# A change to a kernel

A Trainium2 kernel in raw Bass. Each change is traced through the code before it is run; then its result is given, and at the end why.

## The inputs

The reference program's inputs, by name, type and shape:

~~~text
L0_attn_input_embeddings: float32 [8, 256, 128]
L0_attn_token_ids: int32 [2, 256]
L0_attn_w_qkv: float32 [384, 128]
L0_attn_b_qkv: float32 [384]
L0_attn_w_out: float32 [128, 128]
L0_attn_b_out: float32 [128]
L0_ffn_fc1_A: float32 [32, 128, 64]
L0_ffn_fc1_B: float32 [32, 64, 512]
L0_ffn_fc2_A: float32 [32, 512, 64]
L0_ffn_fc2_B: float32 [32, 64, 128]
L0_ffn_fc1_logits: float32 [32]
L0_ffn_fc2_logits: float32 [32]
~~~

## The kernel

This version passes the check below. Parts that the changes do not touch are left out, as marked.

~~~python
from contextlib import ExitStack
import concourse.bass as bass
from concourse import mybir
F32 = mybir.dt.float32
F32R = mybir.dt.float32r
BF16 = mybir.dt.bfloat16
ALU = mybir.AluOpType
ACT = mybir.ActivationFunctionType
AX = mybir.AxisListType
P = 128
B, S, D = 8, 256, 128
H, HD = 16, 8
WIN = 16
HALO = WIN // 2
QB = 32
KW = QB + WIN
NQ = 4
BLOCKS = S // QB
NWIN = BLOCKS + 1
XW = NWIN * QB
TILES = S // P
F = 512
FI = F // P
NP, R = 32, 64
CH = NP * R // P
PAIR = 2
RING = 16
UNDER_WAY = 3
PAIRS = 2 * CH // PAIR
WARM = 8
KK = P // R
LAST = ((0, 1), (2,), (3,))
GT = 4
GROUPS = B * TILES // GT
EPS = 1e-5
SCALE = float(HD) ** -0.5
FIRST_CHUNKS = 3
SPLIT_PAIRS = [i for i in range(7, PAIRS) if i % 2]
HALVES = 4
C_BQKV, C_QM, C_LG, C_END = 0, 3, 7, 7 + 2 * NP
W_V, W_BAND, W_PICK, W_END = 0, D, D + 3 * KW, 2 * D + 3 * KW
def block_kernel(nc, x, xt, w_qk_t, small, v_masks, late, weights, out):
    x_v = x.rearrange("b (t p) d -> p (b t) d", p=P)
    out_v = out.rearrange("b (t p) d -> p (b t) d", p=P)
    weights_v = weights.rearrange("(c p) f -> p c f", p=P)
    with ExitStack() as ctx:
        def sb(name, shape, dt=F32):
            return ctx.enter_context(nc.sbuf_tensor(name, shape, dt))
        def sem(name):
            return ctx.enter_context(nc.semaphore(name))
        small_sb = sb("small_sb", [P, C_END])
        bqkv = small_sb[:, C_BQKV:C_QM]
        qm = small_sb[:, C_QM:C_LG]
        lg = small_sb[:, C_LG:C_END].rearrange("p (n k) -> p n k", n=2)
        v_masks_sb = sb("v_masks_sb", [P, W_END])
        wvT = v_masks_sb[:, W_V:W_BAND]
        band_f = v_masks_sb[:, W_BAND:W_PICK].rearrange("p (n k) -> p n k", n=3)
        pick_f = v_masks_sb[:, W_PICK:W_END]
# ... lines 59 to 63 left out
        pick_bf = sb("pick_bf", [P, P], BF16)
        band_bf = sb("band_bf", [P, BLOCKS, KW], BF16)
        bqm = sb("bqm", [P, NQ])
        row_bias = sb("row_bias", [P, D])
        xT = sb("xT", [P, B, XW])
        qx = sb("qx", [P, BLOCKS, NQ, QB])
        kx = sb("kx", [P, S + WIN])
        v_sb = sb("v_sb", [P, NWIN, NQ * HD])
        vx = sb("vx", [P, 2, NWIN, NQ, NQ, HD + 1])
        top = sb("top", [P, NQ, BLOCKS])
        pr = sb("pr", [P, NQ, BLOCKS, 2 * QB])
        pT = sb("pT", [P, 2, NQ, BLOCKS, 2, QB])
        rden = sb("rden", [P, BLOCKS * NQ])
        cx = sb("cx", [P, BLOCKS, NQ * HD])
        cT = sb("cT", [P, BLOCKS, QB])
        z = sb("z", [P, TILES, D])
        stats = sb("stats", [P, TILES, 6])
        mv = sb("mv", [P, TILES, 2])
        rstd = sb("rstd", [P, TILES])
        xr = sb("xr", [P, B * TILES, D])
# ... lines 84 to 86 left out
        lmax = sb("lmax", [P, 2])
        lsh = sb("lsh", [P, 2, NP])
        lexp = sb("lexp", [P, 2, NP])
        lsum = sb("lsum", [P, 2])
        linv = sb("linv", [P, 2])
        wcol = sb("wcol", [P, 2 * CH])
        parts = sb("parts", [P, RING, D + F])
        narw = sb("narw", [P, HALVES, D])
        narh = sb("narh", [P, HALVES, D], F32R)
        narl = sb("narl", [P, HALVES, D], F32R)
        widh = sb("widh", [P, HALVES, F], F32R)
        widl = sb("widl", [P, HALVES, F], F32R)
        w1h = sb("w1h", [P, F], F32R)
        w1l = sb("w1l", [P, F], F32R)
# ... lines 101 to 112 left out
        halfc = sb("halfc", [P, GT])
        ps = ctx.enter_context(nc.psum_tensor("ps", [P, 8, 512], F32))
        s_ps = ps[:, 0:NQ, 0:BLOCKS * KW]
        v_ps = ps[:, 5, 0:XW]
        y_ps = ps[:, 5, 0:S]
        xt_ps = ps[:, 4, 0:S]
        cx_ps = ps[:, 6, 0:BLOCKS * NQ * (HD + 1)]
        w_ps = ps[:, 7, :]
        w2_ps = ps[:, 7, :]
        h_ps = [ps[:, i, :] for i in range(FI)]
        ff_ps = ps[:, 6, :]
        fl_ps = [ps[:, 4 + t, 0:D] for t in range(GT)]
        def q_ps(b):
            return ps[:, 6, 0:S] if b == 1 else ps[:, 4, 0:S]
        q0_ps = [ps[:, 4, 0:S // 2], ps[:, 3, 0:S // 2]]
        def k_ps(b):
            return ps[:, 7, 0:S] if b == 0 else ps[:, 6, S:2 * S] if b == 1 else ps[:, 4, S:2 * S]
        wqk_loaded = sem("wqk_loaded")
        small_loaded = sem("small_loaded")
        v_masks_loaded = sem("v_masks_loaded")
        late_loaded = sem("late_loaded")
# ... lines 134 to 138 left out
        warmed = sem("warmed")
        xT_cleared = sem("xT_cleared")
        kx_cleared = sem("kx_cleared")
        pr_cleared = sem("pr_cleared")
        vx_cleared = sem("vx_cleared")
        vx_ones = sem("vx_ones")
        consts_made = sem("consts_made")
        masks_made = sem("masks_made")
# ... lines 147 to 151 left out
        wcol_made = sem("wcol_made")
        nar_scaled = sem("nar_scaled")
# ... lines 154 to 157 left out
        v_ready = sem("v_ready")
        v_turned = sem("v_turned")
        v_placed = sem("v_placed")
# ... lines 161 to 170 left out
        z_added = sem("z_added")
# ... lines 172 to 178 left out
        x1T_copied = sem("x1T_copied")
        x1T_split = sem("x1T_split")
        wide_high = sem("wide_high")
        narrow_weighted = sem("narrow_weighted")
        narrow_high = sem("narrow_high")
        wide_low = sem("wide_low")
        narrow_low = sem("narrow_low")
# ... lines 186 to 203 left out
        block = ctx.enter_context(nc.Block())
        def chunk_in(eng, c):
            eng.wait_ge(chunk_loaded[c % UNDER_WAY], 16 * (c // UNDER_WAY + 1))
        split = [c for i in SPLIT_PAIRS for c in range(i * PAIR, (i + 1) * PAIR)]
        @block.sync
        def _(sp):
            sp.dma_start(wqkT[:, :, :], w_qk_t.rearrange("d (n m) -> d n m", n=2)).then_inc(wqk_loaded, 16)
            sp.dma_start(small_sb[:, :], small).then_inc(small_loaded, 16)
            sp.dma_start(v_masks_sb[:, :], v_masks).then_inc(v_masks_loaded, 16)
            def load_xT(b):
                sp.dma_start(xT[:, b, HALO:HALO + S], xt[:, b, :]).then_inc(xT_loaded[b], 16)
            def load_xr(b):
                ts = slice(b * TILES, (b + 1) * TILES)
                sp.dma_start(xr[:, ts, :], x_v[:, ts, :]).then_inc(xr_loaded[b], 16)
            def load_chunk(c):
                if c >= UNDER_WAY:
                    sp.wait_ge(chunk_loaded[c % UNDER_WAY], 16 * (c // UNDER_WAY))
                if c >= RING:
                    sp.wait_ge(chunk_done, c - RING + 1)
                sp.dma_start(parts[:, c % RING, :], weights_v[:, c, :]).then_inc(chunk_loaded[c % UNDER_WAY], 16)
            load_xT(1)
            sp.wait_ge(xT_loaded[0], 16)
            load_chunk(0)
            load_chunk(1)
            load_xT(2)
            load_chunk(2)
            load_xr(0)
            for c in range(3, 2 * CH):
                load_chunk(c)
                if c % 4 == 0 and c // 4 + 2 < B:
                    load_xT(c // 4 + 2)
                if c % 4 == 3 and c // 4 + 1 < B:
                    load_xr(c // 4 + 1)
            for g in range(GROUPS - 1):
                if g < GROUPS - 2:
                    sp.wait_ge(yo_made, GT * (g + 1))
                else:
                    sp.wait_ge(yo_scaled, 1)
                sp.dma_start(out_v[:, g * GT:(g + 1) * GT, :], yo[:, g % 2, :, :]).then_inc(stored[g % 2], 16)
            g = GROUPS - 1
            for tiles in LAST:
                a, e = tiles[0], tiles[-1] + 1
                sp.wait_ge(yo_made, GT * (g - 1) + e)
                sp.dma_start(out_v[:, g * GT + a:g * GT + e, :], yo[:, g % 2, a:e, :]).then_inc(stored[g % 2], 16)
            sp.wait_ge(stored[0], 16 * GROUPS // 2)
            sp.wait_ge(stored[1], 16 * (GROUPS // 2 - 1 + len(LAST)))
        @block.tensor
        def _(pe):
            done_chunks = [0]
            def project(b):
                if b == 0:
                    pe.wait_ge(wqk_loaded, 16)
                elif b >= 2:
                    pe.wait_ge(qk_placed, (NQ + 1) * (b if b > 2 else 1))
                pe.wait_ge(xT_loaded[b], 16)
                if b >= 5:
                    pe.wait_ge(x1T_split, b - 4)
                xb = xT[:, b, HALO:HALO + S]
                if b == 0:
                    for n in range(2):
                        mm = pe.matmul(q0_ps[n], wqkT[:, 0, :], xb[:, n * S // 2:(n + 1) * S // 2],
                                       start=True, stop=True)
                    mm.then_inc(qk_ready, 1)
                else:
                    pe.matmul(q_ps(b), wqkT[:, 0, :], xb, start=True, stop=True).then_inc(qk_ready, 1)
                pe.matmul(k_ps(b), wqkT[:, 1, :], xb, start=True, stop=True).then_inc(qk_ready, 1)
            def values(b):
                if b == 0:
                    pe.wait_ge(v_masks_loaded, 16)
                    pe.wait_ge(xT_cleared, 2)
                if b >= 1:
                    pe.wait_ge(v_turned, b)
                if b >= 2:
                    pe.wait_ge(z_added, b - 1)
                pe.matmul(v_ps, wvT, xT[:, b, :], start=True, stop=True).then_inc(v_ready, 1)
            def scores(b):
                if b == 0:
                    pe.wait_ge(masks_made, 4)
                    pe.wait_ge(kx_cleared, 1)
                else:
                    pe.wait_ge(shifted, 2 * b)
                pe.wait_ge(qk_placed, (NQ + 1) * (b + 1))
                if b == 0:
                    pe.wait_ge(q0_placed, NQ)
                for j in range(NQ):
                    r = slice(QB * j, QB * (j + 1))
                    pe.matmul(s_ps[:, j, :], pick_bf[r, :], band_bf[r, :, :], start=True, stop=False,
                              skip_group_check=True)
                for m in range(BLOCKS):
                    for j in range(NQ):
                        r = slice(QB * j, QB * (j + 1))
                        mm = pe.matmul(s_ps[:, j, m * KW:(m + 1) * KW], qx[r, m, :, :], kx[r, m * QB:m * QB + KW],
                                       start=False, stop=(m == BLOCKS - 1), skip_group_check=True)
                        if m == BLOCKS - 1 and j % 2 == 1:
                            mm.then_inc(scored, 1)
            def attend(b, half):
                if half == 0:
                    pe.wait_ge(p_turned, 2 * (b + 1))
                    pe.wait_ge(v_placed, NQ * (b + 1))
                    if b == 0:
                        pe.wait_ge(vx_ones, 2 * NQ)
                    else:
                        pe.wait_ge(normalised, b)
                for m in range(half * BLOCKS // 2, (half + 1) * BLOCKS // 2):
                    for j in range(NQ):
                        o = cx_ps[QB * j:QB * (j + 1), m * NQ * (HD + 1):(m + 1) * NQ * (HD + 1)]
                        for w in range(2):
                            mm = pe.matmul(o, pT[:, b % 2, j, m, w, :], vx[:, b % 2, m + w, j, :, :],
                                           start=(w == 0), stop=(w == 1))
                if half == 1:
                    mm.then_inc(attended, 1)
            def project_out(b):
                if b > 0:
                    pe.wait_ge(z_added, b)
                pe.wait_ge(v_turned, min(b + 2, B))
                pe.wait_ge(cx_turned, b + 1)
                for t in range(TILES):
                    mm = pe.matmul(y_ps[:, t * D:(t + 1) * D], cT[:, t * GT:(t + 1) * GT, :],
                                   woutT[:, :], start=True, stop=True)
                mm.then_inc(y_ready, 1)
            def turn_x1(b):
                if b > 0:
                    pe.wait_ge(x1T_split, b)
                pe.wait_ge(qk_placed, (NQ + 1) * min(b + 5, B))
                pe.wait_ge(x1_made, b + 1)
                for t in range(TILES):
                    mm = pe.transpose(xt_ps[:, t * P:(t + 1) * P], x1[:, b * TILES + t, :], ident[:, :])
                mm.then_inc(x1_turned, 1)
            def compose(count):
                for c in range(done_chunks[0], done_chunks[0] + count):
# ... lines 334 to 336 left out
                    if c in split:
# ... lines 338 to 340 left out
                        pe.wait_ge(narrow_low, k + 1)
                        pe.matmul(w_ps, narh[:, n, :], widh[:, n, :], start=start, stop=False, skip_group_check=True)
                        pe.matmul(w_ps, narh[:, n, :], widl[:, n, :], start=False, stop=False, skip_group_check=True)
                        mm = pe.matmul(w_ps, narl[:, n, :], widh[:, n, :], start=False, stop=stop,
                                       skip_group_check=True)
                    else:
                        i = c // PAIR
                        pe.wait_ge(nar_scaled, i + 1 - sum(p < i for p in SPLIT_PAIRS))
                        mm = pe.matmul(w_ps, parts[:, c % RING, 0:D], parts[:, c % RING, D:], start=start, stop=stop,
                                       skip_group_check=True)
                    mm.then_inc(chunk_done, 1)
                done_chunks[0] += count
            def ff_in(g, i):
                f = slice(i * P, (i + 1) * P)
                tokens = slice(g * GT * P, (g + 1) * GT * P)
                pe.wait_ge(x1T_split, 2 * (g + 1))
                if g > 0:
                    pe.wait_ge(h_done, FI * (g - 1) + i + 1)
                pe.matmul(h_ps[i], w1h[:, f], x1h[:, tokens], start=True, stop=False)
                pe.matmul(h_ps[i], w1h[:, f], x1l[:, tokens], start=False, stop=False)
                pe.matmul(h_ps[i], w1l[:, f], x1h[:, tokens], start=False, stop=True).then_inc(h_ready, 1)
            def ff_out(g, i):
                pe.wait_ge(h_done, FI * g + i + 1)
                for t in range(GT):
                    mm = pe.matmul(ff_ps[:, t * D:(t + 1) * D], hT[:, i, t * P:(t + 1) * P], w2[:, i, :],
                                   start=(i == 0 and t == 0), stop=(i == FI - 1), skip_group_check=True)
                return mm
            def ff_tile(g, t, i):
                pe.wait_ge(h_done, FI * g + i + 1)
                return pe.matmul(fl_ps[t], hT[:, i, t * P:(t + 1) * P], w2[:, i, :],
                                 start=(i == 0), stop=(i == FI - 1))
# ... lines 372 to 383 left out
            pe.matmul(ps[:, 6, 0:D], bqkv[:, 2:3].broadcast_to([P, P]), woutT[:, :],
                      start=True, stop=True).then_inc(rowb_ready, 1)
            for b in range(B - 1):
                scores(b + 1)
# ... lines 388 to 416 left out
            for i in range(FI):
                mm = pe.transpose(w2_ps[:, i * D:(i + 1) * D], w2t[:, i * P:(i + 1) * P], ident[:, :])
            mm.then_inc(w2_ready, 1)
            ff_in(1, 1)
            project_out(b)
# ... lines 422 to 431 left out
            for g in range(1, GROUPS - 1):
                pe.wait_ge(zz_made, g)
                for i in range(FI):
                    mm = ff_out(g, i)
                mm.then_inc(ff_ready, 1)
                for i in range(FI):
                    ff_in(g + 1, i)
# ... lines 439 to 453 left out
        def _(act):
            act.dma_start(xT[:, 0, HALO:HALO + S], xt[:, 0, :]).then_inc(xT_loaded[0], 16)
            act.dma_start(late_sb[:, :], late).then_inc(late_loaded, 16)
            act.wait_ge(warm_made, 1)
            act.activation(warm[:, :], warm_in[:, 0:1], ACT.Exp).then_inc(warmed, 1)
            def place_q(b):
                act.wait_ge(qk_ready, 2 * b + 2 if b > 0 else 1)
                if b > 0:
                    act.wait_ge(scored, 2 * b)
                if b == 0:
                    for u in range(NQ):
                        act.activation(qx[:, 0:BLOCKS // 2, u, :], q0_ps[0].rearrange("p (m q) -> p m q", q=QB),
                                       ACT.Identity, bias=bqm[:, u:u + 1],
                                       scale=qm[:, u:u + 1]).then_inc(qk_placed, 1)
                    return
                for u in range(NQ):
                    act.activation(qx[:, :, u, :], q_ps(b).rearrange("p (m q) -> p m q", q=QB), ACT.Identity,
                                   bias=bqm[:, u:u + 1],
                                   scale=qm[:, u:u + 1]).then_inc(qk_placed, 1)
            def place_k(b):
                act.wait_ge(qk_ready, 2 * (b + 1))
                act.activation(kx[:, HALO:HALO + S], k_ps(b), ACT.Identity,
                               bias=bqkv[:, 1:2]).then_inc(qk_placed, 1)
            def place_v(b):
                act.wait_ge(v_turned, b + 1)
                for u in range(NQ):
                    r = slice(QB * u, QB * (u + 1))
                    act.activation(vx[r, b % 2, :, :, u, 0:HD], v_sb[r, :, :].rearrange("p m (j d) -> p m j d", j=NQ),
                                   ACT.Copy).then_inc(v_placed, 1)
            def exponentials(b, n):
                act.wait_ge(shifted, 2 * b + n + 1)
                p = pr[:, 2 * n:2 * n + 2, :, 0:KW].rearrange("p c m k -> p (c m) k")
                act.activation(p, p, ACT.Exp).then_inc(exp_done, 1)
            def round_chunk(k):
                c, n = split[k], k % HALVES
                chunk_in(act, c)
                act.wait_ge(wcol_made, 1)
                if k >= HALVES:
                    act.wait_ge(chunk_done, split[k - HALVES] + 1)
                act.activation(widh[:, n, :], parts[:, c % RING, D:], ACT.Copy).then_inc(wide_high, 1)
                act.activation(narw[:, n, :], parts[:, c % RING, 0:D], ACT.Identity,
                               scale=wcol[:, c:c + 1]).then_inc(narrow_weighted, 1)
                act.wait_ge(narrow_weighted, k + 1)
                act.activation(narh[:, n, :], narw[:, n, :], ACT.Copy).then_inc(narrow_high, 1)
            def copy_x1T(b):
                act.wait_ge(x1_turned, b + 1)
                act.activation(x1h[:, b * S:(b + 1) * S], xt_ps, ACT.Copy).then_inc(x1T_copied, 1)
            def gelu(g, i):
                act.wait_ge(h_ready, FI * g + i + 1)
                if g > 0:
                    act.wait_ge(ff_ready, g)
                act.activation(hT[:, i, :], h_ps[i], ACT.Gelu_apprx_tanh).then_inc(h_done, 1)
# ... lines 506 to 508 left out
            act.activation(lexp[:, :, :], lsh[:, :, :], ACT.Exp).then_inc(lg_exp, 1)
            act.wait_ge(vx_cleared, 2)
            place_v(0)
            act.wait_ge(kx_cleared, 1)
            for b in range(-1, B - 1):
# ... lines 514 to 528 left out
                if b == 2:
                    act.wait_ge(chunk_done, CH)
                    act.activation(w1h[:, :], w_ps, ACT.Copy).then_inc(w1_copied, 1)
                if b >= 0:
                    place_v(b + 1)
            act.wait_ge(chunk_done, 2 * CH)
            act.activation(w2t[:, :], w_ps, ACT.Copy).then_inc(w2t_copied, 1)
            gelu(0, 0)
            gelu(0, 1)
# ... lines 538 to 540 left out
            act.wait_ge(w2_ready, 1)
            act.activation(w2[:, :, :].rearrange("p i d -> p (i d)"), w2_ps, ACT.Copy).then_inc(w2_copied, 1)
            copy_x1T(B - 2)
            gelu(1, 0)
# ... lines 545 to 550 left out
                    gelu(g, i)
        @block.vector
        def _(dve):
            dve.memset(warm_in[:, :], 0.0).then_inc(warm_made, 1)
            dve.memset(xT[:, :, 0:HALO], 0.0).then_inc(xT_cleared, 1)
            dve.memset(xT[:, :, HALO + S:], 0.0).then_inc(xT_cleared, 1)
            dve.memset(kx[:, :], 0.0).then_inc(kx_cleared, 1)
            dve.memset(pr[:, :, :, KW:].rearrange("p c m k -> p (c m) k"), 0.0).then_inc(pr_cleared, 1)
            dve.wait_ge(vx_cleared, 2)
            for n in range(2):
                for u in range(NQ):
                    dve.memset(vx[QB * u:QB * (u + 1), n, :, :, u, HD], 1.0).then_inc(vx_ones, 1)
            dve.wait_ge(small_loaded, 16)
            dve.tensor_scalar(bqm[:, :], qm, bqkv[:, 0:1], None, ALU.mult).then_inc(bqm_made, 1)
            dve.tensor_reduce(lmax[:, :], lg, AX.X, ALU.max).then_inc(lg_step, 1)
            dve.wait_ge(lg_step, 1)
            dve.tensor_tensor(lsh[:, :, :], lg, lmax[:, :].unsqueeze(2).broadcast_to([P, 2, NP]),
                              ALU.subtract).then_inc(lg_step, 1)
            dve.wait_ge(qk_ready, 1)
            dve.wait_ge(bqm_made, 1)
            for u in range(NQ):
                dve.tensor_scalar(qx[:, BLOCKS // 2:, u, :], q0_ps[1].rearrange("p (m q) -> p m q", q=QB),
                                  qm[:, u:u + 1], bqm[:, u:u + 1], ALU.mult, ALU.add).then_inc(q0_placed, 1)
            dve.wait_ge(qk_ready, 2)
            dve.wait_ge(kx_cleared, 1)
            dve.tensor_scalar(kx[:, HALO:HALO + S], k_ps(0), bqkv[:, 1:2], None, ALU.add).then_inc(qk_placed, 1)
            dve.wait_ge(v_ready, 1)
            dve.transpose(v_sb[:, :, :].rearrange("p m c -> p (m c)"), v_ps).then_inc(v_turned, 1)
            dve.wait_ge(lg_exp, 1)
            dve.tensor_reduce(lsum[:, :], lexp[:, :, :], AX.X, ALU.add).then_inc(lg_step, 1)
            dve.wait_ge(lg_step, 3)
            dve.reciprocal(linv[:, :], lsum[:, :]).then_inc(lg_step, 1)
            dve.wait_ge(lg_step, 4)
            dve.tensor_tensor(wcol[:, :].rearrange("p (n c) -> p n c", n=2), lexp[:, :, 0:CH],
                              linv[:, :].unsqueeze(2).broadcast_to([P, 2, CH]), ALU.mult).then_inc(wcol_made, 1)
            dve.wait_ge(pr_cleared, 1)
            def shift(b, n):
                s4 = s_ps[:, 2 * n:2 * n + 2, :].rearrange("p c (m k) -> p c m k", k=KW)
                t3 = top[:, 2 * n:2 * n + 2, :]
                dve.wait_ge(scored, 2 * b + n + 1)
                dve.tensor_reduce(t3, s4, AX.X, ALU.max).then_inc(max_found, 1)
                dve.wait_ge(max_found, 2 * b + n + 1)
                dve.tensor_tensor(pr[:, 2 * n:2 * n + 2, :, 0:KW], s4,
                                  t3.unsqueeze(3).broadcast_to([P, 2, BLOCKS, KW]),
                                  ALU.subtract).then_inc(shifted, 1)
            def turn_p(b, n):
                dve.wait_ge(exp_done, 2 * b + n + 1)
                dve.transpose(pT[:, b % 2, 2 * n:2 * n + 2, :, :, :].rearrange("p c m w q -> p (c m w q)"),
                              pr[:, 2 * n:2 * n + 2, :, :].rearrange("p c m k -> p (c m k)")).then_inc(p_turned, 1)
            def turn_v(b):
                dve.wait_ge(v_ready, b + 1)
                if b > 0:
                    dve.wait_ge(v_placed, NQ * b)
                dve.transpose(v_sb[:, :, :].rearrange("p m c -> p (m c)"), v_ps).then_inc(v_turned, 1)
            def normalise(b):
                c3 = cx_ps.rearrange("p (g e) -> p g e", e=HD + 1)
                dve.wait_ge(attended, b + 1)
                dve.reciprocal(rden[:, :], c3[:, :, HD]).then_inc(den_inverted, 1)
                dve.wait_ge(den_inverted, b + 1)
                dve.tensor_tensor(cx[:, :, :].rearrange("p m (u d) -> p (m u) d", u=NQ), c3[:, :, 0:HD],
                                  rden[:, :].unsqueeze(2).broadcast_to([P, BLOCKS * NQ, HD]),
                                  ALU.mult).then_inc(normalised, 1)
                dve.wait_ge(normalised, b + 1)
                if b > 0:
                    dve.wait_ge(y_ready, b)
                dve.transpose(cT[:, :, :].rearrange("p m q -> p (m q)"),
                              cx[:, :, :].rearrange("p m e -> p (m e)")).then_inc(cx_turned, 1)
            def add_residual(b):
                dve.wait_ge(y_ready, b + 1)
                dve.wait_ge(x_biased, b + 1)
                if b > 0:
                    dve.wait_ge(x1_centred, b)
                dve.tensor_tensor(z[:, :, :], y_ps.rearrange("p (t d) -> p t d", t=TILES),
                                  xr[:, b * TILES:(b + 1) * TILES, :], ALU.add).then_inc(z_added, 1)
                dve.wait_ge(z_added, b + 1)
                for t in range(TILES):
                    dve.bn_stats(stats[:, t, :], z[:, t, :]).then_inc(stats_made, 1)
            def moments(b):
                dve.wait_ge(stats_made, TILES * (b + 1))
                for t in range(TILES):
                    dve.bn_aggr(mv[:, t, :], stats[:, t, :]).then_inc(mv_made, 1)
            def split_x1T(b):
                dve.wait_ge(x1T_copied, b + 1)
                s_ = slice(b * S, (b + 1) * S)
                dve.tensor_tensor(x1l[:, s_], xt_ps, x1h[:, s_], ALU.subtract).then_inc(x1T_split, 1)
            def add_eps(g, a, e):
                dve.wait_ge(mv2_made, GT * g + e)
                dve.tensor_scalar(veps2[:, g % 2, a:e], mv2[:, g % 2, a:e, 1], EPS, None,
                                  ALU.add).then_inc(var2_eps, 1)
            def second_norm(g):
                n = g % 2
                dve.wait_ge(ff_ready, g + 1)
                dve.tensor_tensor(zz[:, n, :, :], ff_ps.rearrange("p (t d) -> p t d", t=GT),
                                  x1[:, g * GT:(g + 1) * GT, :], ALU.add).then_inc(zz_made, 1)
                dve.wait_ge(zz_made, g + 1)
                for t in range(GT):
                    dve.bn_stats(stats2[:, n, t, :], zz[:, n, t, :]).then_inc(stats2_made, 1)
                dve.wait_ge(stats2_made, GT * (g + 1))
                for t in range(GT):
                    dve.bn_aggr(mv2[:, n, t, :], stats2[:, n, t, :]).then_inc(mv2_made, 1)
                add_eps(g, 0, GT)
            def finish(g):
                second_norm(g)
                dve.wait_ge(rstd2_made, g + 1)
                for t in range(GT):
                    scale_tile(g, t)
            def scale_tile(g, t):
                n = g % 2
                dve.tensor_scalar(yo[:, n, t, :], zz[:, n, t, :], mv2[:, n, t, 0:1], rstd2[:, n, t:t + 1],
                                  ALU.subtract, ALU.mult).then_inc(yo_made, 1)
            for b in range(-1, B - 1):
# ... lines 662 to 675 left out
                if b == -1:
                    dve.wait_ge(rowb_ready, 1)
                    dve.tensor_tensor(row_bias[:, :], ps[:, 6, 0:D], bout, ALU.add).then_inc(rowb_made, 1)
                if b >= 1:
                    moments(b - 1)
# ... lines 681 to 712 left out
                    scale_tile(g, t)
        @block.gpsimd
        def _(pool):
            pool.memset(vx[:, 0, :, :, :, :], 0.0).then_inc(vx_cleared, 1)
            pool.memset(vx[:, 1, :, :, :, :], 0.0).then_inc(vx_cleared, 1)
            pool.memset(epsc[:, :], EPS).then_inc(consts_made, 1)
            pool.memset(halfc[:, :], -0.5).then_inc(consts_made, 1)
            pool.wait_ge(v_masks_loaded, 16)
            pool.tensor_copy(band_bf[:, 0, :], band_f[:, 0, :]).then_inc(masks_made, 1)
            pool.tensor_copy(band_bf[:, 1:BLOCKS - 1, :],
                             band_f[:, 1:2, :].broadcast_to([P, BLOCKS - 2, KW])).then_inc(masks_made, 1)
            pool.tensor_copy(band_bf[:, BLOCKS - 1, :], band_f[:, 2, :]).then_inc(masks_made, 1)
            pool.tensor_copy(pick_bf[:, :], pick_f).then_inc(masks_made, 1)
            def scale_pair(i):
                cs = slice(i * PAIR, (i + 1) * PAIR)
                for c in range(i * PAIR, (i + 1) * PAIR):
                    chunk_in(pool, c)
                r = slice(i * PAIR % RING, i * PAIR % RING + PAIR)
                pool.tensor_tensor(parts[:, r, 0:D], parts[:, r, 0:D],
                                   wcol[:, cs].unsqueeze(2).broadcast_to([P, PAIR, D]),
                                   ALU.mult).then_inc(nar_scaled, 1)
            def split_chunk(k):
                c, n = split[k], k % HALVES
                pool.wait_ge(wide_high, k + 1)
                pool.tensor_tensor(widl[:, n, :], parts[:, c % RING, D:], widh[:, n, :],
                                   ALU.subtract).then_inc(wide_low, 1)
                pool.wait_ge(narrow_high, k + 1)
                pool.tensor_tensor(narl[:, n, :], narw[:, n, :], narh[:, n, :],
                                   ALU.subtract).then_inc(narrow_low, 1)
            def bias_x(b):
                pool.wait_ge(xr_loaded[b], 16)
                xb = xr[:, b * TILES:(b + 1) * TILES, :]
                pool.tensor_tensor(xb, xb, row_bias[:, :].unsqueeze(1).broadcast_to([P, TILES, D]),
                                   ALU.add).then_inc(x_biased, 1)
            def normalise_z(b):
                x1b = x1[:, b * TILES:(b + 1) * TILES, :]
                pool.wait_ge(mv_made, TILES * (b + 1))
                if b > 0:
                    pool.wait_ge(x1_made, b)
                pool.tensor_tensor(rstd[:, :], mv[:, :, 1], epsc[:, 0:TILES], ALU.add).then_inc(var_eps, 1)
                pool.wait_ge(var_eps, b + 1)
                pool.tensor_tensor(rstd[:, :], rstd[:, :], halfc[:, 0:TILES], ALU.pow).then_inc(rstd_made, 1)
                pool.tensor_tensor(x1b, z[:, :, :], mv[:, :, 0:1].broadcast_to([P, TILES, D]),
                                   ALU.subtract).then_inc(x1_centred, 1)
                pool.wait_ge(rstd_made, b + 1)
                pool.wait_ge(x1_centred, b + 1)
                pool.tensor_tensor(x1b, x1b, rstd[:, :].unsqueeze(2).broadcast_to([P, TILES, D]),
                                   ALU.mult).then_inc(x1_made, 1)
            pool.wait_ge(wcol_made, 1)
            scale_pair(0)
            scale_pair(1)
# ... lines 764 to 768 left out
            for b in range(B):
                if b + 1 < B:
                    bias_x(b + 1)
                for i in (2 * b + 4, 2 * b + 5):
                    if i < PAIRS and i not in SPLIT_PAIRS:
                        scale_pair(i)
                for k, c in enumerate(split):
                    if c // 4 == b + 2:
# ... lines 777 to 780 left out
            def power(g, a, e):
                n = g % 2
                pool.tensor_tensor(rstd2[:, n, a:e], veps2[:, n, a:e], halfc[:, a:e], ALU.pow).then_inc(rstd2_made, 1)
# ... lines 784 to 801 left out
def shape_constants():
    import numpy as np
    eye = np.eye(P, dtype=np.float32)
    r = np.arange(P)[:, None] % QB
    pick = (r == (np.arange(P)[None, :] % QB)).astype(np.float32)
    w = np.arange(KW)[None, :]
    band = np.stack([(w >= r) & (w <= r + WIN) & (w >= HALO),
                     (w >= r) & (w <= r + WIN),
                     (w >= r) & (w <= r + WIN) & (w < KW - HALO)], axis=1)
    band = np.where(band, 0.0, -1e30).astype(np.float32)
    qmask = ((np.arange(P)[:, None] // HD) % NQ == np.arange(NQ)[None, :]) * SCALE
    return eye, pick, band.reshape(P, 3 * KW), qmask.astype(np.float32)
def kernel(**inputs):
    import numpy as np
    import concourse.bacc as bacc
    from concourse.bass_utils import run_bass_kernel_spmd
    eye, pick, band, qmask = shape_constants()
    x = np.asarray(inputs["L0_attn_input_embeddings"])
    w_qkv = np.asarray(inputs["L0_attn_w_qkv"])
    lg = np.stack([np.asarray(inputs["L0_ffn_fc1_logits"]), np.asarray(inputs["L0_ffn_fc2_logits"])])
    lg_rows = np.stack([np.concatenate([lg[:, k::KK], lg[:, 1 - k::KK]], axis=1) for k in range(KK)])
    narrow = np.concatenate([np.asarray(inputs["L0_ffn_fc1_A"]).transpose(0, 2, 1).reshape(NP * R, D),
                             np.asarray(inputs["L0_ffn_fc2_B"]).reshape(NP * R, D)])
    wide = np.concatenate([np.asarray(inputs["L0_ffn_fc1_B"]).reshape(NP * R, F),
                           np.asarray(inputs["L0_ffn_fc2_A"]).transpose(0, 2, 1).reshape(NP * R, F)])
    w_v_t = w_qkv[2 * D:].T.reshape(D, NQ, NQ, HD).transpose(0, 2, 1, 3).reshape(D, D)
    rows = {
        "x": x,
        "x_t": x.transpose(2, 0, 1),
        "w_qk_t": w_qkv[:2 * D].T,
        "small": np.concatenate([np.asarray(inputs["L0_attn_b_qkv"]).reshape(3, D).T, qmask,
                                 np.repeat(lg_rows.reshape(KK, 2 * NP), R, axis=0)], axis=1),
        "v_masks": np.concatenate([w_v_t, band, pick], axis=1),
        "late": np.concatenate([np.asarray(inputs["L0_attn_w_out"]).T, eye,
                                np.tile(np.asarray(inputs["L0_attn_b_out"])[None, :], (P, 1))], axis=1),
        "weights": np.concatenate([narrow, wide], axis=1),
    }
    arrays = {"in_" + n: np.ascontiguousarray(a) for n, a in rows.items()}
    nc = bacc.Bacc("TRN2", target_bir_lowering=False, num_devices=1)
    args = [nc.dram_tensor(n, a.shape, F32, kind="ExternalInput").ap() for n, a in arrays.items()]
    out = nc.dram_tensor("out", (B, S, D), F32, kind="ExternalOutput").ap()
    block_kernel(nc, *args, out)
    r = run_bass_kernel_spmd(nc, [arrays], core_ids=[0])
    return r.results[0]["out"]
~~~

## The check

Each version is built for the chip and then run in the instruction-level simulator with its race detector on. The run must end, and the outputs must be finite and agree with the reference within bounds. A version can fail by a data race, a semaphore race, a deadlock, NaN or inf, wrong values, a read of memory that it has not written, or a refusal by the build. The simulator fills memory that was never written with NaN and refuses most reads of bytes that still belong to an earlier tile. The race detector takes semaphore waits and drains, with what follows from them, as order. Queue order serves between TensorE's matmuls and transposes, except in the row-tile case below; on another engine it does not order a compute instruction's write after an earlier compute instruction's read, whatever the distance. It also counts as data races, when nothing orders them, two engines on one PSUM bank and 32-partition quadrant, reads included; two matmuls from different row tiles of one tiling mode into one bank and quadrant; and two Pool instructions in which different Q7 cores both read or both write the same 16 partitions, the cores being counted from each operand's start partition. A wait on an engine's compute instruction covers its earlier compute instructions. Most reads of SBUF or PSUM bytes last written under another tensor's name are refused, padding included.

## Change 1, to the kernel above

~~~diff
--- before.py
+++ after.py
@@ -16,8 +16,11 @@
 KW = QB + WIN
 NQ = 4
 BLOCKS = S // QB
-NWIN = BLOCKS + 1
-XW = NWIN * QB
+MATES = BLOCKS // 2
+KB = 2 * KW // QB
+VB = KB + 1
+V_STEP = 2 * KW + WIN
+XW = S + WIN
 TILES = S // P
 F = 512
 FI = F // P
@@ -37,7 +40,7 @@
 FIRST_CHUNKS = 3
 SPLIT_PAIRS = [i for i in range(7, PAIRS) if i % 2]
 HALVES = 4
-C_BQKV, C_QM, C_LG, C_END = 0, 3, 7, 7 + 2 * NP
+C_BQKV, C_QM, C_ONES, C_LG, C_END = 0, 3, 7, 7 + VB * NQ, 7 + VB * NQ + 2 * NP
 W_V, W_BAND, W_PICK, W_END = 0, D, D + 3 * KW, 2 * D + 3 * KW
 def block_kernel(nc, x, xt, w_qk_t, small, v_masks, late, weights, out):
     x_v = x.rearrange("b (t p) d -> p (b t) d", p=P)
@@ -50,7 +53,8 @@
             return ctx.enter_context(nc.semaphore(name))
         small_sb = sb("small_sb", [P, C_END])
         bqkv = small_sb[:, C_BQKV:C_QM]
-        qm = small_sb[:, C_QM:C_LG]
+        qm = small_sb[:, C_QM:C_ONES]
+        ones = small_sb[:, C_ONES:C_LG].rearrange("p (w u) -> p w u", w=VB)
         lg = small_sb[:, C_LG:C_END].rearrange("p (n k) -> p n k", n=2)
         v_masks_sb = sb("v_masks_sb", [P, W_END])
         wvT = v_masks_sb[:, W_V:W_BAND]
@@ -68,11 +72,11 @@
         xT = sb("xT", [P, B, XW])
         qx = sb("qx", [P, BLOCKS, NQ, QB])
         kx = sb("kx", [P, S + WIN])
-        v_sb = sb("v_sb", [P, NWIN, NQ * HD])
-        vx = sb("vx", [P, 2, NWIN, NQ, NQ, HD + 1])
+        v_sb = sb("v_sb", [P, MATES * VB, NQ * HD])
+        vx = sb("vx", [P, 2, MATES, VB, NQ, NQ, HD + 1])
         top = sb("top", [P, NQ, BLOCKS])
-        pr = sb("pr", [P, NQ, BLOCKS, 2 * QB])
-        pT = sb("pT", [P, 2, NQ, BLOCKS, 2, QB])
+        pr = sb("pr", [P, NQ, BLOCKS, KW])
+        pT = sb("pT", [P, 2, NQ, MATES * KB, QB])
         rden = sb("rden", [P, BLOCKS * NQ])
         cx = sb("cx", [P, BLOCKS, NQ * HD])
         cT = sb("cT", [P, BLOCKS, QB])
@@ -91,7 +95,6 @@
         linv = sb("linv", [P, 2])
         wcol = sb("wcol", [P, 2 * CH])
         parts = sb("parts", [P, RING, D + F])
-        narw = sb("narw", [P, HALVES, D])
         narh = sb("narh", [P, HALVES, D], F32R)
         narl = sb("narl", [P, HALVES, D], F32R)
         widh = sb("widh", [P, HALVES, F], F32R)
@@ -113,8 +116,8 @@
         halfc = sb("halfc", [P, GT])
         ps = ctx.enter_context(nc.psum_tensor("ps", [P, 8, 512], F32))
         s_ps = ps[:, 0:NQ, 0:BLOCKS * KW]
-        v_ps = ps[:, 5, 0:XW]
-        y_ps = ps[:, 5, 0:S]
+        def windows(row, step, mate, width):
+            return bass.AP(row.tensor, row.offset, [row.ap[0], [step, MATES], [mate, 2], [1, width]])
         xt_ps = ps[:, 4, 0:S]
         cx_ps = ps[:, 6, 0:BLOCKS * NQ * (HD + 1)]
         w_ps = ps[:, 7, :]
@@ -122,6 +125,10 @@
         h_ps = [ps[:, i, :] for i in range(FI)]
         ff_ps = ps[:, 6, :]
         fl_ps = [ps[:, 4 + t, 0:D] for t in range(GT)]
+        def y_ps(b):
+            if b < B - 2:
+                return ps[:, 2:2 + TILES, BLOCKS * KW:BLOCKS * KW + D]
+            return ps[:, 5, 0:S].rearrange("p (t d) -> p t d", t=TILES)
         def q_ps(b):
             return ps[:, 6, 0:S] if b == 1 else ps[:, 4, 0:S]
         q0_ps = [ps[:, 4, 0:S // 2], ps[:, 3, 0:S // 2]]
@@ -139,7 +146,7 @@
         warmed = sem("warmed")
         xT_cleared = sem("xT_cleared")
         kx_cleared = sem("kx_cleared")
-        pr_cleared = sem("pr_cleared")
+        gaps_cleared = sem("gaps_cleared")
         vx_cleared = sem("vx_cleared")
         vx_ones = sem("vx_ones")
         consts_made = sem("consts_made")
@@ -179,7 +186,6 @@
         x1T_copied = sem("x1T_copied")
         x1T_split = sem("x1T_split")
         wide_high = sem("wide_high")
-        narrow_weighted = sem("narrow_weighted")
         narrow_high = sem("narrow_high")
         wide_low = sem("wide_low")
         narrow_low = sem("narrow_low")
@@ -271,11 +277,11 @@
                 if b == 0:
                     pe.wait_ge(v_masks_loaded, 16)
                     pe.wait_ge(xT_cleared, 2)
+                    pe.wait_ge(gaps_cleared, 1)
                 if b >= 1:
                     pe.wait_ge(v_turned, b)
-                if b >= 2:
-                    pe.wait_ge(z_added, b - 1)
-                pe.matmul(v_ps, wvT, xT[:, b, :], start=True, stop=True).then_inc(v_ready, 1)
+                pe.matmul(windows(ps[:, 5, :], V_STEP, KW + WIN, KW), wvT, windows(xT[:, b, :], 2 * QB, QB, KW),
+                          start=True, stop=True).then_inc(v_ready, 1)
             def scores(b):
                 if b == 0:
                     pe.wait_ge(masks_made, 4)
@@ -301,15 +307,23 @@
                     pe.wait_ge(p_turned, 2 * (b + 1))
                     pe.wait_ge(v_placed, NQ * (b + 1))
                     if b == 0:
-                        pe.wait_ge(vx_ones, 2 * NQ)
+                        pe.wait_ge(vx_ones, VB)
                     else:
                         pe.wait_ge(normalised, b)
-                for m in range(half * BLOCKS // 2, (half + 1) * BLOCKS // 2):
-                    for j in range(NQ):
-                        o = cx_ps[QB * j:QB * (j + 1), m * NQ * (HD + 1):(m + 1) * NQ * (HD + 1)]
-                        for w in range(2):
-                            mm = pe.matmul(o, pT[:, b % 2, j, m, w, :], vx[:, b % 2, m + w, j, :, :],
-                                           start=(w == 0), stop=(w == 1))
+                e = NQ * (HD + 1)
+                for i in range(half * MATES // 2, (half + 1) * MATES // 2):
+                    for w in range(KB):
+                        for j in range(NQ):
+                            r = slice(QB * j, QB * (j + 1))
+                            if w == 0:
+                                o, v = cx_ps[r, 2 * i * e:(2 * i + 1) * e], vx[:, b % 2, i, 0, j, :, :]
+                            elif w == 1:
+                                o = cx_ps[r, 2 * i * e:(2 * i + 2) * e].rearrange("p (m e) -> p m e", m=2)
+                                v = vx[:, b % 2, i, 1:3, j, :, :].rearrange("p m u d -> p m (u d)")
+                            else:
+                                o, v = cx_ps[r, (2 * i + 1) * e:(2 * i + 2) * e], vx[:, b % 2, i, 3, j, :, :]
+                            mm = pe.matmul(o, pT[:, b % 2, j, i * KB + w, :], v, start=(w == 0),
+                                           stop=(w == KB - 1), skip_group_check=True)
                 if half == 1:
                     mm.then_inc(attended, 1)
             def project_out(b):
@@ -317,8 +331,9 @@
                     pe.wait_ge(z_added, b)
                 pe.wait_ge(v_turned, min(b + 2, B))
                 pe.wait_ge(cx_turned, b + 1)
+                y = y_ps(b)
                 for t in range(TILES):
-                    mm = pe.matmul(y_ps[:, t * D:(t + 1) * D], cT[:, t * GT:(t + 1) * GT, :],
+                    mm = pe.matmul(y[:, t, :], cT[:, t * GT:(t + 1) * GT, :],
                                    woutT[:, :], start=True, stop=True)
                 mm.then_inc(y_ready, 1)
             def turn_x1(b):
@@ -345,7 +360,7 @@
                                        skip_group_check=True)
                     else:
                         i = c // PAIR
-                        pe.wait_ge(nar_scaled, i + 1 - sum(p < i for p in SPLIT_PAIRS))
+                        pe.wait_ge(nar_scaled, i + 1)
                         mm = pe.matmul(w_ps, parts[:, c % RING, 0:D], parts[:, c % RING, D:], start=start, stop=stop,
                                        skip_group_check=True)
                     mm.then_inc(chunk_done, 1)
@@ -478,23 +493,20 @@
                 act.wait_ge(v_turned, b + 1)
                 for u in range(NQ):
                     r = slice(QB * u, QB * (u + 1))
-                    act.activation(vx[r, b % 2, :, :, u, 0:HD], v_sb[r, :, :].rearrange("p m (j d) -> p m j d", j=NQ),
+                    act.activation(vx[r, b % 2, :, :, :, u, 0:HD].rearrange("p i w j d -> p (i w) j d"),
+                                   v_sb[r, :, :].rearrange("p m (j d) -> p m j d", j=NQ),
                                    ACT.Copy).then_inc(v_placed, 1)
             def exponentials(b, n):
                 act.wait_ge(shifted, 2 * b + n + 1)
-                p = pr[:, 2 * n:2 * n + 2, :, 0:KW].rearrange("p c m k -> p (c m) k")
+                p = pr[:, 2 * n:2 * n + 2, :, :].rearrange("p c m k -> p (c m) k")
                 act.activation(p, p, ACT.Exp).then_inc(exp_done, 1)
             def round_chunk(k):
                 c, n = split[k], k % HALVES
-                chunk_in(act, c)
-                act.wait_ge(wcol_made, 1)
+                act.wait_ge(nar_scaled, c // PAIR + 1)
                 if k >= HALVES:
                     act.wait_ge(chunk_done, split[k - HALVES] + 1)
                 act.activation(widh[:, n, :], parts[:, c % RING, D:], ACT.Copy).then_inc(wide_high, 1)
-                act.activation(narw[:, n, :], parts[:, c % RING, 0:D], ACT.Identity,
-                               scale=wcol[:, c:c + 1]).then_inc(narrow_weighted, 1)
-                act.wait_ge(narrow_weighted, k + 1)
-                act.activation(narh[:, n, :], narw[:, n, :], ACT.Copy).then_inc(narrow_high, 1)
+                act.activation(narh[:, n, :], parts[:, c % RING, 0:D], ACT.Copy).then_inc(narrow_high, 1)
             def copy_x1T(b):
                 act.wait_ge(x1_turned, b + 1)
                 act.activation(x1h[:, b * S:(b + 1) * S], xt_ps, ACT.Copy).then_inc(x1T_copied, 1)
@@ -551,15 +563,17 @@
                     gelu(g, i)
         @block.vector
         def _(dve):
+            def turn_v(b):
+                dve.wait_ge(v_ready, b + 1)
+                if b > 0:
+                    dve.wait_ge(v_placed, NQ * b)
+                dve.transpose(v_sb[:, :, :].rearrange("p (i h w) c -> p i h (w c)", i=MATES, h=2), windows(ps[:, 5, :], V_STEP, KW, 2 * QB)).then_inc(v_turned, 1)
             dve.memset(warm_in[:, :], 0.0).then_inc(warm_made, 1)
             dve.memset(xT[:, :, 0:HALO], 0.0).then_inc(xT_cleared, 1)
             dve.memset(xT[:, :, HALO + S:], 0.0).then_inc(xT_cleared, 1)
             dve.memset(kx[:, :], 0.0).then_inc(kx_cleared, 1)
-            dve.memset(pr[:, :, :, KW:].rearrange("p c m k -> p (c m) k"), 0.0).then_inc(pr_cleared, 1)
-            dve.wait_ge(vx_cleared, 2)
-            for n in range(2):
-                for u in range(NQ):
-                    dve.memset(vx[QB * u:QB * (u + 1), n, :, :, u, HD], 1.0).then_inc(vx_ones, 1)
+            gaps = ps[:, 5, 0:MATES * V_STEP].rearrange("p (i k) -> p i k", k=V_STEP)[:, :, KW:KW + WIN]
+            dve.memset(gaps, 0.0).then_inc(gaps_cleared, 1)
             dve.wait_ge(small_loaded, 16)
             dve.tensor_scalar(bqm[:, :], qm, bqkv[:, 0:1], None, ALU.mult).then_inc(bqm_made, 1)
             dve.tensor_reduce(lmax[:, :], lg, AX.X, ALU.max).then_inc(lg_step, 1)
@@ -574,8 +588,8 @@
             dve.wait_ge(qk_ready, 2)
             dve.wait_ge(kx_cleared, 1)
             dve.tensor_scalar(kx[:, HALO:HALO + S], k_ps(0), bqkv[:, 1:2], None, ALU.add).then_inc(qk_placed, 1)
-            dve.wait_ge(v_ready, 1)
-            dve.transpose(v_sb[:, :, :].rearrange("p m c -> p (m c)"), v_ps).then_inc(v_turned, 1)
+            dve.wait_ge(gaps_cleared, 1)
+            turn_v(0)
             dve.wait_ge(lg_exp, 1)
             dve.tensor_reduce(lsum[:, :], lexp[:, :, :], AX.X, ALU.add).then_inc(lg_step, 1)
             dve.wait_ge(lg_step, 3)
@@ -583,25 +597,19 @@
             dve.wait_ge(lg_step, 4)
             dve.tensor_tensor(wcol[:, :].rearrange("p (n c) -> p n c", n=2), lexp[:, :, 0:CH],
                               linv[:, :].unsqueeze(2).broadcast_to([P, 2, CH]), ALU.mult).then_inc(wcol_made, 1)
-            dve.wait_ge(pr_cleared, 1)
             def shift(b, n):
                 s4 = s_ps[:, 2 * n:2 * n + 2, :].rearrange("p c (m k) -> p c m k", k=KW)
                 t3 = top[:, 2 * n:2 * n + 2, :]
                 dve.wait_ge(scored, 2 * b + n + 1)
                 dve.tensor_reduce(t3, s4, AX.X, ALU.max).then_inc(max_found, 1)
                 dve.wait_ge(max_found, 2 * b + n + 1)
-                dve.tensor_tensor(pr[:, 2 * n:2 * n + 2, :, 0:KW], s4,
+                dve.tensor_tensor(pr[:, 2 * n:2 * n + 2, :, :], s4,
                                   t3.unsqueeze(3).broadcast_to([P, 2, BLOCKS, KW]),
                                   ALU.subtract).then_inc(shifted, 1)
             def turn_p(b, n):
                 dve.wait_ge(exp_done, 2 * b + n + 1)
-                dve.transpose(pT[:, b % 2, 2 * n:2 * n + 2, :, :, :].rearrange("p c m w q -> p (c m w q)"),
+                dve.transpose(pT[:, b % 2, 2 * n:2 * n + 2, :, :].rearrange("p c m q -> p (c m q)"),
                               pr[:, 2 * n:2 * n + 2, :, :].rearrange("p c m k -> p (c m k)")).then_inc(p_turned, 1)
-            def turn_v(b):
-                dve.wait_ge(v_ready, b + 1)
-                if b > 0:
-                    dve.wait_ge(v_placed, NQ * b)
-                dve.transpose(v_sb[:, :, :].rearrange("p m c -> p (m c)"), v_ps).then_inc(v_turned, 1)
             def normalise(b):
                 c3 = cx_ps.rearrange("p (g e) -> p g e", e=HD + 1)
                 dve.wait_ge(attended, b + 1)
@@ -620,7 +628,7 @@
                 dve.wait_ge(x_biased, b + 1)
                 if b > 0:
                     dve.wait_ge(x1_centred, b)
-                dve.tensor_tensor(z[:, :, :], y_ps.rearrange("p (t d) -> p t d", t=TILES),
+                dve.tensor_tensor(z[:, :, :], y_ps(b),
                                   xr[:, b * TILES:(b + 1) * TILES, :], ALU.add).then_inc(z_added, 1)
                 dve.wait_ge(z_added, b + 1)
                 for t in range(TILES):
@@ -713,8 +721,8 @@
                     scale_tile(g, t)
         @block.gpsimd
         def _(pool):
-            pool.memset(vx[:, 0, :, :, :, :], 0.0).then_inc(vx_cleared, 1)
-            pool.memset(vx[:, 1, :, :, :, :], 0.0).then_inc(vx_cleared, 1)
+            pool.memset(vx[:, 0, :, :, :, :, :], 0.0).then_inc(vx_cleared, 1)
+            pool.memset(vx[:, 1, :, :, :, :, :], 0.0).then_inc(vx_cleared, 1)
             pool.memset(epsc[:, :], EPS).then_inc(consts_made, 1)
             pool.memset(halfc[:, :], -0.5).then_inc(consts_made, 1)
             pool.wait_ge(v_masks_loaded, 16)
@@ -723,6 +731,12 @@
                              band_f[:, 1:2, :].broadcast_to([P, BLOCKS - 2, KW])).then_inc(masks_made, 1)
             pool.tensor_copy(band_bf[:, BLOCKS - 1, :], band_f[:, 2, :]).then_inc(masks_made, 1)
             pool.tensor_copy(pick_bf[:, :], pick_f).then_inc(masks_made, 1)
+            pool.wait_ge(small_loaded, 16)
+            pool.wait_ge(vx_cleared, 2)
+            for w in range(VB):
+                pool.tensor_copy(vx[:, :, :, w, :, :, HD].rearrange("p n i j u -> p (n i) j u"),
+                                 ones[:, w, :].unsqueeze(1).unsqueeze(1).broadcast_to(
+                                     [P, 2 * MATES, NQ, NQ])).then_inc(vx_ones, 1)
             def scale_pair(i):
                 cs = slice(i * PAIR, (i + 1) * PAIR)
                 for c in range(i * PAIR, (i + 1) * PAIR):
@@ -737,7 +751,7 @@
                 pool.tensor_tensor(widl[:, n, :], parts[:, c % RING, D:], widh[:, n, :],
                                    ALU.subtract).then_inc(wide_low, 1)
                 pool.wait_ge(narrow_high, k + 1)
-                pool.tensor_tensor(narl[:, n, :], narw[:, n, :], narh[:, n, :],
+                pool.tensor_tensor(narl[:, n, :], parts[:, c % RING, 0:D], narh[:, n, :],
                                    ALU.subtract).then_inc(narrow_low, 1)
             def bias_x(b):
                 pool.wait_ge(xr_loaded[b], 16)
@@ -770,7 +784,7 @@
                 if b + 1 < B:
                     bias_x(b + 1)
                 for i in (2 * b + 4, 2 * b + 5):
-                    if i < PAIRS and i not in SPLIT_PAIRS:
+                    if i < PAIRS:
                         scale_pair(i)
                 for k, c in enumerate(split):
                     if c // 4 == b + 2:
@@ -810,12 +824,16 @@
                      (w >= r) & (w <= r + WIN) & (w < KW - HALO)], axis=1)
     band = np.where(band, 0.0, -1e30).astype(np.float32)
     qmask = ((np.arange(P)[:, None] // HD) % NQ == np.arange(NQ)[None, :]) * SCALE
-    return eye, pick, band.reshape(P, 3 * KW), qmask.astype(np.float32)
+    k = np.arange(P)[:, None, None] % QB
+    w = np.arange(VB)[None, :, None]
+    counted = (w == 0) | (w == VB - 1) | (k // WIN == w - 1)
+    ones = counted & (np.arange(P)[:, None, None] // QB == np.arange(NQ)[None, None, :])
+    return eye, pick, band.reshape(P, 3 * KW), qmask.astype(np.float32), ones.reshape(P, VB * NQ).astype(np.float32)
 def kernel(**inputs):
     import numpy as np
     import concourse.bacc as bacc
     from concourse.bass_utils import run_bass_kernel_spmd
-    eye, pick, band, qmask = shape_constants()
+    eye, pick, band, qmask, ones = shape_constants()
     x = np.asarray(inputs["L0_attn_input_embeddings"])
     w_qkv = np.asarray(inputs["L0_attn_w_qkv"])
     lg = np.stack([np.asarray(inputs["L0_ffn_fc1_logits"]), np.asarray(inputs["L0_ffn_fc2_logits"])])
@@ -829,7 +847,7 @@
         "x": x,
         "x_t": x.transpose(2, 0, 1),
         "w_qk_t": w_qkv[:2 * D].T,
-        "small": np.concatenate([np.asarray(inputs["L0_attn_b_qkv"]).reshape(3, D).T, qmask,
+        "small": np.concatenate([np.asarray(inputs["L0_attn_b_qkv"]).reshape(3, D).T, qmask, ones,
                                  np.repeat(lg_rows.reshape(KK, 2 * NP), R, axis=0)], axis=1),
         "v_masks": np.concatenate([w_v_t, band, pick], axis=1),
         "late": np.concatenate([np.asarray(inputs["L0_attn_w_out"]).T, eye,
~~~

### Trace

1. Hunks in order.
 - Constants: MATES=4, KB=3, VB=4, V_STEP=112, XW=272.
 - `small` gains 16 `ones` columns: C_LG=23, C_END=87.
 - `v_sb` becomes 16 blocks, `vx` [2,4,4,4,4,9], `pr` [4,8,48], `pT` [2,4,12,32]. `narw` goes.
 - `windows` builds overlapping patterns. `y_ps(b)` is banks 2 and 3, columns 384:512, for b<6, else bank 5.
 - `gaps_cleared` replaces `pr_cleared`. `narrow_weighted` goes.
 - `values` loses `z_added` and gains `gaps_cleared`. `attend` is rewritten in pairs. `project_out` and `add_residual` use `y_ps(b)`.
 - Compose waits `nar_scaled, i + 1`; `round_chunk` waits on the scaled pair; Pool scales every pair.
 - `turn_v` reads windows. The ones move from Vector memsets to Pool copies. Host arrays follow.

2. `values` geometry. The moving operand is `windows(xT[:, b, :], 64, 32, 48)`: starts 0, 32, 64, 96, ..., 224. The last column is 224+47=271, inside 272. Halo columns are cleared (`xT_cleared` 2) and the rest is loaded. There are 384 moving columns, under 512. The output `windows(ps[:, 5, :], 112, 64, 48)` writes i*112+0..47 and i*112+64..111; the last is 447. Nothing is written twice, and one bank holds it.

3. Are the 16 gap columns written before `turn_v` reads them? The memset covers i*112+48..63 for i=0..3 in fp32, legal for Vector in PSUM. `values(0)` waits `gaps_cleared, 1`, and so does Vector before `turn_v(0)`. Later `values` calls write only their own columns, so the zeros survive: first_mm clears bits, not data, as the Trainium skill's PSUM page states.

4. `turn_v` reads i*112+{0,48}+0..63. Its four 32-blocks are m0 keys 0..31; m0 keys 32..47 plus zeros; zeros plus m1 keys 0..15; m1 keys 16..47. Output and input are both [P,4,2,64], 512 elements per partition, and `v_sb` is 16*32=512. The overlap is only in a read. Each innermost run of 64 is two whole 32-blocks. Three free dimensions fit an operand's four-dimensional layout. Whether the builder's transpose wants a flat shape cannot be seen, since other calls flatten first; this is a small residual doubt.

5. `pr` to `pT`. A pair is 96 contiguous values, three blocks: m0 0..31; m0 32..47 with m1 0..15; m1 16..47. Per half, input is 2*8*48=768 and output 2*12*32=768. No pad column remains, so `pr_cleared` had nothing left to protect. Does `shift(b+1)` overwrite `pr` before `turn_p(b)` has read it? Its own `wait_ge(max_found, ...)` covers earlier Vector instructions, which orders the write.

6. Ones. For w=0 and w=3 every key counts; for w=1 keys 0..15; for w=2 keys 16..31; always only partition group u. That matches step 4. The copy's output is [P,8,4,4]: n stride 2304 is four times i stride 576, so the merge is legal. The input broadcasts to the same shape. Pool waits `small_loaded` and `vx_cleared, 2`; four increments meet `vx_ones, VB`. `place_v` writes columns 0:8 and this writes column 8, so they are disjoint. Both vx halves are filled.

7. `attend` bits, i=0, quadrant j. w=0 starts on columns 0..35 and clears the bank's bits in that quadrant. w=1 adds on 0..35 and overwrites 36..71, whose bits are clear. w=2 adds on 36..71. At i=1 the start clears bits only, and pair 0 is complete. The last pair ends at 288. Every matmul has K=128, so there is one row tile with four column tiles. Shapes for w=1 are [32,2,36] and [P,2,36]. The values and denominators come out right.

8. Weights. Split pairs are 7, 9, 11, 13, 15. Pool iteration b scales 2b+4 and 2b+5: pair 7 at b=1, pair 15 at b=5, each before the split chunks with `c // 4 == b + 2` (14 and 15 at b=1; 30 and 31 at b=5). Pairs 2 and 3 fall in left-out lines. `nar_scaled, i + 1` now counts all pairs. Scalar waits 8 for c=14, and that increment follows Pool's `chunk_in`, so the wide read is ordered too. Pool's own read of scaled `parts` is behind `narrow_high`, which follows `nar_scaled`. The slot is reloaded only after `chunk_done`, behind `narrow_low`.

9. Can Scalar wait for a scale that Pool reaches only after Scalar's later work? The calls to `round_chunk` are left out; Pool scales before its split in the same iteration, so equal placement closes no cycle. No cycle is shown.

10. Banks 2 and 3 now hold y beside scores. Does a y start spoil an open score group? `scores` issues its whole group in one call and matmuls complete in order, so it does not. Does `project_out(b)` write while `shift` reads those banks? It waits `cx_turned, b + 1`, covering Vector work before `normalise(b)`; if both halves of `shift(b+1)` come earlier, this closes for them. Does `scores` write while `add_residual` reads? It waits `shifted, 2 * b`, which covers a residual add placed before that shift. The loop bodies fixing both orders are left out, so this remains the main risk of type B.

11. Bank 5. With y(0..5) gone, `values(b)` needs only `v_turned, b`; y(6) and y(7) wait `v_turned, 8`, after the last values read. y(7) also waits `z_added, 7`. The dropped `z_added` wait is covered for bank 5.

12. Host order is bias 3, qm 4, ones 16, logits 64, total 87, matching the slices. `narw` frees 2 KiB; `v_sb` grows by 7*32*4=896 bytes, `vx` by 2*7*144*4=8064, while `pr` shrinks by 2 KiB and `pT` by 4 KiB. Net growth is under 1 KiB; the full total cannot be formed.

13. Weighing: geometry, bits, counts and constants agree. The riskiest new access is y in banks 2 and 3 beside scores; `cx_turned, b + 1` and `shifted, 2 * b` would order it, given suitable unseen call order. No printed line shows a failure, so a pass is forecast, with a bank conflict as the chief alternative.

Verdict before the run: it passes the check (chance of passing: 66 in 100).

### Result

The version passed the check. It also gave the right result on a Trainium2 chip.

## Why change 1 passed

A near version failed with a data race:

~~~text
RaceCondition: Serialization hazard (Pool instruction with Q7 core 2 writing SBUF partitions 32-47 then Pool instruction with Q7 core 0 writing SBUF partitions 32-47): the earlier instruction is Pool instruction #12 and engine Pool is only synchronized with Pool instructions through #6 when the current instruction issues; two Q7 cores both reading, or both writing, the same 16 SBUF partitions at the same time can corrupt data and hang the Pool engine (seen on trn2 hardware). Make the Pool engine wait for the earlier instruction's completion before it issues the current one.
Earlier instruction:
[cut]
~~~

From that version to this one (the hunks that bear on the fault; 3 others are left out):

~~~diff
--- before.py
+++ after.py
@@ -308,5 +308,5 @@
                     pe.wait_ge(v_placed, NQ * (b + 1))
                     if b == 0:
-                        pe.wait_ge(vx_ones, 2 * NQ)
+                        pe.wait_ge(vx_ones, VB)
                     else:
                         pe.wait_ge(normalised, b)
@@ -734,11 +734,8 @@
             pool.wait_ge(small_loaded, 16)
             pool.wait_ge(vx_cleared, 2)
-            for u in range(NQ):
-                r = slice(QB * u, QB * (u + 1))
-                vu = vx[r, :, :, :, :, u, HD].rearrange("p n i w j -> p (n i) w j")
-                pool.memset(vu[:, :, 0::VB - 1, :], 1.0).then_inc(vx_ones, 1)
-                half = key_half[r, :].unsqueeze(1).unsqueeze(3)
-                pool.tensor_copy(vu[:, :, 1:VB - 1, :],
-                                 half.broadcast_to([QB, 2 * MATES, VB - 2, NQ])).then_inc(vx_ones, 1)
+            for w in range(VB):
+                pool.tensor_copy(vx[:, :, :, w, :, :, HD].rearrange("p n i j u -> p (n i) j u"),
+                                 ones[:, w, :].unsqueeze(1).unsqueeze(1).broadcast_to(
+                                     [P, 2 * MATES, NQ, NQ])).then_inc(vx_ones, 1)
             def scale_pair(i):
                 cs = slice(i * PAIR, (i + 1) * PAIR)
@@ -828,11 +825,14 @@
     band = np.where(band, 0.0, -1e30).astype(np.float32)
     qmask = ((np.arange(P)[:, None] // HD) % NQ == np.arange(NQ)[None, :]) * SCALE
-    key_half = (r % QB // WIN == np.arange(2)[None, :]).astype(np.float32)
-    return eye, pick, band.reshape(P, 3 * KW), qmask.astype(np.float32), key_half
+    k = np.arange(P)[:, None, None] % QB
+    w = np.arange(VB)[None, :, None]
+    counted = (w == 0) | (w == VB - 1) | (k // WIN == w - 1)
+    ones = counted & (np.arange(P)[:, None, None] // QB == np.arange(NQ)[None, None, :])
+    return eye, pick, band.reshape(P, 3 * KW), qmask.astype(np.float32), ones.reshape(P, VB * NQ).astype(np.float32)
 def kernel(**inputs):
     import numpy as np
     import concourse.bacc as bacc
     from concourse.bass_utils import run_bass_kernel_spmd
-    eye, pick, band, qmask, key_half = shape_constants()
+    eye, pick, band, qmask, ones = shape_constants()
     x = np.asarray(inputs["L0_attn_input_embeddings"])
     w_qkv = np.asarray(inputs["L0_attn_w_qkv"])
~~~

The easiest place to break was the move of the ones from Vector memsets, each on one 32-partition group, to Pool. The rule, from the check and the message: Pool cores are counted from each operand's start partition, and two cores may not both write the same 16 partitions unordered.

This version writes `vx[:, :, :, w, :, :, HD]`, so each of the four copies starts at partition 0, as do the memsets and mask copies before them. Partitions 32-47 stay with core 2. The host-made `ones` mask supplies the zeros outside group u, so no partition slice is needed.

The near version used `r = slice(QB * u, QB * (u + 1))` on Pool. At u=1 the operand starts at 32, so core 0 writes 32-47. The message names #12, core 2 on those partitions, with Pool synchronized only through #6. Likely #12 is the `pick_bf` copy and #6 the second `vx` memset: two more memsets and four mask copies make six instructions. `pool.wait_ge(vx_cleared, 2)` covers only the `vx` memsets. In the kernel before the change the sliced writes ran on Vector, where Q7 cores play no part.

The trace in hindsight. The forecast was right, but the place most likely to break was not tested. Step 6 checks the shape, values, waits and count of the ones copies, never their start partition or the Q7 cores. Steps 5, 9 and 10 rest partly on left-out call order, and step 8 leaves pairs 2 and 3 to unseen lines. The run settles for the simulator the transpose shape doubt of step 4, the cycle doubt of step 9 and the bank 2 and 3 doubt of step 10. The chip run gave the right result too.

To carry over. When per-group writes move from Vector to Pool, check each Pool operand's start partition against the Pool instructions still unordered before it. Full-partition operands with a mask keep one core per 16 partitions.
